# A change to a kernel

A Trainium2 kernel in Tile. Each change is traced through the code before it is run; then its result is given, and at the end why.

## The kernel

This version passes the check below. Parts that the changes do not touch are left out, as marked.

~~~python
import collections
import itertools
import math
from contextlib import ExitStack
import concourse.bass as bass
import concourse.tile as tile
from concourse import mybir
from concourse.bass import ds
from concourse.masks import make_identity
from concourse._compat import with_exitstack
F32 = mybir.dt.float32
BF16 = mybir.dt.bfloat16
F32R = mybir.dt.float32r
F16 = mybir.dt.float16
I32 = mybir.dt.int32
I16 = mybir.dt.int16
AF = mybir.ActivationFunctionType
OP = mybir.AluOpType
AX = mybir.AxisListType
DVE = mybir.EngineType.DVE
SP = mybir.EngineType.SP
ACT = mybir.EngineType.Activation
P = 128
FAR = 16383
LN_EPS = 1e-5
TOP_K = 2
CAPACITY_FACTOR = 1.25
PE = mybir.EngineType.PE
POOL = mybir.EngineType.Pool
# ... lines 30 to 48 left out
):
    nc = tc.nc
    N, D = x.shape
    (E,) = src.shape
    NE, _, FF = w1.shape
    NT = -(-N // P)
    ND = D // P
    NF = FF // P
    NCH = -(-E // P)
    NSB = -(-NCH // P)
    NPAD = NT * P
    NC = -(-NPAD // (2 * P))
    NPR = NC * P
    PK = 2 * NT
    TB = 7
    WP = 5
    WE = 512
# ... lines 66 to 70 left out
    whole = [(0, WE)] * WP
    assert NT % TB == 0 and D == 2 * P and N % 2 == 0 and PK <= P and E >= WE and NC % WP == 0
    NB_T = NT // TB
    QT = 4
    GC = 36
    GE = GC * P
    NQ = 14
    NGT = (NT - 4) * QT // (NQ + QT)
    NDT = NT - NGT
    G0 = NDT - 1 - -(-NGT * NQ // QT)
    GM = -(-GC // NQ)
    assert E >= GE and NQ > QT and G0 >= 2
    const = ctx.enter_context(tc.tile_pool(name="const", bufs=1))
    big = ctx.enter_context(tc.tile_pool(name="big", bufs=1))
    main = ExitStack()
    wide = main.enter_context(tc.tile_pool(name="wide", bufs=1))
    ap = main.enter_context(tc.tile_pool(name="ap", bufs=1))
    slots = main.enter_context(tc.tile_pool(name="slots", bufs=1))
    op2 = main.enter_context(tc.tile_pool(name="oh", bufs=2))
    dram = ctx.enter_context(tc.tile_pool(name="dram", bufs=1, space=bass.MemoryType.DRAM))
    def rows_of(i):
        return min(P, N - i * P)
    def node_rows(i):
        r = rows_of(i)
        return [(0, i * P, r)] + ([(r, 0, P - r)] if r < P else [])
    def bcast_row(pool, v, name, eng):
        t = pool.tile([P, v.shape[0]], F32, name=name)
        eng.dma_start(out=t, in_=v.partition_broadcast(P))
        return t
    NW = NC // WP
    WA = 3
    WN = WP * P
    WT = 2 * WN // P
    HG = 16
    def unit():
        return op2.tile([P, HG * (P + PK) // 2], F32, name="unit")
    assert HG * (P + PK) // 2 >= WP * P * 2 <= TB * D and NB_T % 2 == 1 and WN % P == 0
    SLOT = [0, 1, 2, 3, 4, 6, 5]
    HK = NT // 2
    assert NT == 2 * HK + 1
    dinv = big.tile([P, NT], F32, name="dinv")
    rs = big.tile([P, NT], F32, name="rs")
    sc = big.tile([P, NT], F32, name="sc")
    bad_i = big.tile([P, 1], I32, name="bad_i")
    mean2 = big.tile([P, NT], F32, name="mean2")
    rstd2 = big.tile([P, NT], F32, name="rstd2")
    hs_d = dram.tile([NPAD, D], F32, name="hs_d")
    hl_d = dram.tile([NPAD, 2 * D], F32, name="hl_d")
    tot = big.tile([P, 4], F32, name="tot")
    g_src = big.tile([P, NGT, GC], I32, name="g_src")
    g_dst = big.tile([P, NGT, GC], I32, name="g_dst")
    g_neg = g_dst.bitcast(F32)
    g_first = big.tile([P, NGT], F32, name="g_first")
    g_before = big.tile([P, NGT], F32, name="g_before")
    g_part = big.tile([P, 1], F32, name="g_part")
    deg = big.tile([P, NT], F32, name="deg")
    g_at = big.tile([P, NGT], I32, name="g_at")
    x1_d = dram.tile([NPAD, D], F32, name="x1_d")
    hp2 = [None] * NB_T
    pk_d = dram.tile([NSB * P * P, 2], F32, name="pk_d")
    ident_r = const.tile([P, P], F32R, name="ident_r")
    ident = ident_r.bitcast(F32)
    ident_b = const.tile([P, P], BF16, name="ident_b")
    iota_f = const.tile([P, P], F32, name="iota_f")
    ones = const.tile([P, P], F32, name="ones")
    acc = const.tile([P, D], F32, name="acc")
    back = const.tile([P, NE], F32, name="back")
    iota2 = wide.tile([P, P, 2], BF16, name="iota2")
    keyT = wide.tile([P, NPR], BF16, name="keyT")
    loT = wide.tile([P, NPR], BF16, name="loT")
    early = ap.tile([P, NT * P], F32, name="early", tag="a1")
    room = [0]
    def in_early(words, dtype):
        room[0] += words
        return early[:, room[0] - words : room[0]].bitcast(dtype)
    hk = []
    def h_room(i):
        t = ap.tile([P, NT * P], F32, name="hk", tag=f"a{i}")
        hk.append((i * HK, HK, t[:, : HK * D].rearrange("p (t d) -> p t d", d=D)))
    h_room(0)
    hk2 = wide.tile([P, 1, D], F32, name="hk2")
    def h_at(n, m=1):
        i = min(n // HK, 2)
        return hk[i][2][:, n - i * HK : n - i * HK + m, :]
    order = ExitStack()
    order.enter_context(tc.manual_schedule(engines={PE, DVE, ACT, SP, POOL}))
    with ExitStack() as ph:
        ep = ph.enter_context(tc.tile_pool(name="ep", bufs=1))
        wp = ph.enter_context(tc.tile_pool(name="wp", bufs=1))
        xt_ = ph.enter_context(tc.tile_pool(name="xt_", bufs=2))
        ps_t = ph.enter_context(tc.tile_pool(name="ps_t", bufs=2, space=bass.MemoryType.PSUM))
        ps_h = ph.enter_context(tc.tile_pool(name="ps_h", bufs=2, space=bass.MemoryType.PSUM))
        ps_k = ph.enter_context(tc.tile_pool(name="ps_k", bufs=1, space=bass.MemoryType.PSUM))
        ps_c = ph.enter_context(tc.tile_pool(name="ps_c", bufs=1, space=bass.MemoryType.PSUM))
# ... lines 165 to 167 left out
        edges = slots.tile([P, 2, NSB, P], I32, name="edges", tag="s1")
# ... lines 169 to 188 left out
        def x_room(i):
            if i % 2 == 0:
                x_two[0] = slots.tile([P, 2, TB, D], F32, name="xb", tag=f"s{2 + i // 2}")
            xbs[i] = x_two[0][:, i % 2]
            if i == NB_T - 1:
                xbs[NB_T] = x_two[0][:, 1].rearrange("p t d -> p (t d)")
        def x_load(i, held=False):
            xb = xbs[i]
            if held:
# ... lines 198 to 207 left out
        w_sb = ep.tile([P, ND, D], F32, name="w_sb")
# ... lines 209 to 214 left out
        NG = NW * P
# ... lines 216 to 219 left out
        mean_m = ep.tile([P, P], F32, name="mean_m")
        nc.vector.memset(mean_m, 1.0 / D)
        ones_b = ep.tile([P, 1], BF16, name="ones_b")
        nc.vector.memset(ones_b, 1.0)
        ident_0 = ep.tile([P, P], F32, name="ident_0")
        make_identity(nc, ident_0)
        to_node = ep.tile([P, P // 2, 2], F32, name="to_node")
# ... lines 227 to 230 left out
        q_i = ep.tile([P, NC], I32, name="q_i")
# ... lines 232 to 240 left out
        gi = ep.tile([P, 2 * NGT + 1], I32, name="gi")
# ... lines 242 to 244 left out
        q_f = ep.tile([P, NC], F32, name="q_f")
        nc.vector.tensor_copy(q_f, q_i)
        q_a = ep.tile([P, NC], F32, name="q_a")
        nc.vector.tensor_scalar(q_a, q_f, -1.0, 0.5, op0=OP.mult, op1=OP.add)
        q_n = ep.tile([P, NC], F32, name="q_n")
# ... lines 250 to 258 left out
        base = ep.tile([P, NW, WP], F32, name="base")
# ... lines 260 to 264 left out
        none = ep.tile([P, NC], F32, name="none")
        nc.vector.tensor_scalar(none, q_f, float(N), float(WE), op0=OP.is_ge, op1=OP.mult)
# ... lines 267 to 269 left out
        pw = ps_h.tile([P, 2, D], F32, name="p")
# ... lines 271 to 275 left out
        pcnt = ps_c.tile([P, P], F32, name="pcnt")
        s_f = ep.tile([P, NSB], F32, name="s_f")
# ... lines 278 to 289 left out
        st_f = ep.tile([P, NW], F32, name="st_f")
        st_i = ep.tile([P, NW], I32, name="st_i")
        st_a = ep.tile([P, NW, WP], F32, name="st_a")
# ... lines 293 to 295 left out
        pk = slots.tile([P, NSB, P, 2], F32, name="pk", tag="s0")
# ... lines 297 to 316 left out
        NH = -(-NT // 2)
        def h_step(m, between):
            if m < NH:
                nt = min(2, NT - 2 * m)
                pt = ps_t.tile([P, 2, ND, P], F32, name="pt")
# ... lines 322 to 327 left out
                xT = xt_.tile([P, 2, ND, P], F32, name="xT")
# ... lines 329 to 331 left out
            if m > 0:
                nt, xT = turned.pop(m - 1)
                p = ps_h.tile([P, 2, D], F32, name="p")
# ... lines 335 to 342 left out
        def h_some(n, between=lambda: None):
            for m in itertools.islice(steps, n):
                h_step(m, between)
                n -= 1
            return n == 0
        st = ep.tile([P, NT, 6], F32, name="st")
        def x_stats(i):
            for t in range(TB):
                nc.vector.bn_stats(st[:, i * TB + t, :], xbs[i][:, t, :])
        r_f = ep.tile([P, NC], F32, name="r_f")
        r_i = ep.tile([P, NC], I32, name="r_i")
# ... lines 354 to 407 left out
        ev = slots.tile([P, NW, WT, 2, P // 2], BF16, name="ev", tag=f"s{NB_T - 1}")
        kts, pkts = {}, {}
        def keys(w):
            key = kts[w] = wp.tile([P, WP, P], BF16, name="key")
            s = slice(w * WP, (w + 1) * WP)
            nc.vector.tensor_tensor(
                key, runs[w][:, :, :, 0], q_n[:, s].unsqueeze(2).to_broadcast([P, WP, P]),
                OP.subtract,
            )
        def turn_keys(w):
            key = kts.pop(w)
            lo = runs[w].rearrange("p j e f -> p j (e f)").bitcast(BF16)
            lo = lo.rearrange("p j (e f) -> p j e f", f=4)
            pks = [ps_k.tile([P, WP, P], BF16, name=f"pk{i}") for i in range(2)]
            for j in range(WP):
                nc.tensor.transpose(pks[0][:, j, :], key[:, j, :], ident_b)
            for j in range(WP):
                nc.tensor.transpose(pks[1][:, j, :], lo[:, j, :, 3], ident_b)
            pkts[w] = pks
        def keep_keys(w):
            for v, pk_ in zip((keyT, loT), pkts.pop(w)):
                nc.scalar.copy(
                    v[:, w * WN : (w + 1) * WN].rearrange("s (p j) -> s p j", j=WP),
                    pk_.rearrange("s j p -> s p j"),
                )
        def key_hots(w):
            for k in range(2):
                nc.vector.tensor_scalar(
                    ev[:, w, :, k, :],
                    keyT[:, w * WN : (w + 1) * WN].rearrange("s (t q) -> s t q", q=P // 2),
                    float((k + 1) * NT), None, op0=OP.is_lt,
                )
# ... lines 440 to 442 left out
        dm = ep.tile([P, NT], F32, name="dm")
        va = ep.tile([P, NT], F32, name="va")
        def x_rstd(b0, b1):
            t = slice(b0 * TB, b1 * TB)
            nc.vector.tensor_tensor(dm[:, t], st[:, t, 1], st[:, t, 4], OP.subtract)
            nc.vector.tensor_tensor(va[:, t], st[:, t, 2], st[:, t, 5], OP.add)
            nc.vector.scalar_tensor_tensor(
                dm[:, t], dm[:, t], 0.25, dm[:, t], op0=OP.mult, op1=OP.mult
            )
            nc.vector.scalar_tensor_tensor(
                va[:, t], va[:, t], 1.0 / D, dm[:, t], op0=OP.mult, op1=OP.add
            )
            nc.vector.tensor_scalar(va[:, t], va[:, t], LN_EPS, None, op0=OP.add)
        def x_root(f0, f1):
            t = slice(f0 * TB, f1 * TB)
            nc.scalar.activation(rs[:, t], va[:, t], AF.Sqrt)
        both = ep.tile([P, NT], F32, name="both")
        pdeg, pnode = (pcnt[:, NW + k * NT : NW + (k + 1) * NT] for k in range(2))
        def degrees(w):
            t0, t1 = w * WT, min((w + 1) * WT, NT)
            for n in range(t0, t1):
                nc.tensor.matmul(
                    pdeg[:, n : n + 1], ev[:, w, n - t0].rearrange("s k q -> s (k q)"), ones_b,
                    start=True, stop=True, skip_group_check=True,
                )
        def of_window(w):
            return slice(w * WT, min((w + 1) * WT, NT))
        def keep_both(w):
            nc.scalar.copy(both[:, of_window(w)], pdeg[:, of_window(w)])
        def by_node(w):
            nc.tensor.matmul(
                pnode[:, of_window(w)], to_node.rearrange("p q j -> p (q j)"),
                both[:, of_window(w)], start=True, stop=True, skip_group_check=True,
            )
        def add_own(w):
            nc.vector.tensor_scalar(
                deg[:, of_window(w)], pnode[:, of_window(w)], 1.0, None, op0=OP.add
            )
        def root(w):
            nc.scalar.activation(dinv[:, of_window(w)], deg[:, of_window(w)], AF.Sqrt)
        def scales(w):
            t = of_window(w)
            nc.vector.tensor_tensor(sc[:, t], rs[:, t], dinv[:, t], OP.mult)
            nc.vector.reciprocal(sc[:, t], sc[:, t])
            nc.vector.reciprocal(dinv[:, t], dinv[:, t])
        left = [min(TB, NT - i * TB) for i in range(NB_T)]
        def part_of(n):
            i, t = divmod(n, TB)
            if hp2[i] is None:
                hp2[i] = slots.tile([P, TB, 2, D], F32R, name=f"hp{i}", tag=f"s{SLOT[i]}")
            return i, [hp2[i][:, t, k, :] for k in range(2)], h_at(n)[:, 0, :], sc[:, n : n + 1]
        def high(n):
            _, (hi, _), h, s = part_of(n)
            nc.scalar.activation(hi, h, AF.Copy, scale=s)
        def low(n):
            i, (hi, lo), h, s = part_of(n)
            nc.vector.scalar_tensor_tensor(
                lo, h, s, hi.bitcast(F32), op0=OP.mult, op1=OP.subtract
            )
            left[i] -= 1
            if left[i] == 0:
                nc.sync.dma_start(
                    out=hl_d[i * TB * P : (i + 1) * TB * P, :]
                    .rearrange("(t p) d -> p t d", p=P),
                    in_=hp2[i].rearrange("p t k d -> p t (k d)").bitcast(F32),
                )
        ns = iter(range(NT))
        def some_parts(k):
            for n in itertools.islice(ns, k):
                high(n)
                low(n)
        h_some(2)
        search(0)
        h_some(2)
        x_load(3, True)
        search(1)
        x_stats(0)
# ... lines 520 to 522 left out
        h_some(2)
        x_load(4, True)
        search(3)
        x_stats(2)
# ... lines 527 to 551 left out
        def run(todo):
            for f, *a in todo:
                f(*a)
        lows = []
        late_act[10].append((x_load, 5, True))
        late_act[13].append((x_load, 6, True))
        for m in steps:
            run(pe[m])
# ... lines 560 to 569 left out
    with main:
        b_bc = bcast_row(wide, gnn_b, "b_bc", nc.sync)
        a_bc = bcast_row(wide, prelu_a, "a_bc", nc.sync)
        br_bc = bcast_row(const, br, "br_bc", nc.sync)
        wr_sb = const.tile([P, ND, NE], F32, name="wr_sb")
        nc.sync.dma_start(out=wr_sb, in_=wr.rearrange("(k p) e -> p k e", p=P))
        np_ = main.enter_context(tc.tile_pool(name="np", bufs=3))
        sp_ = main.enter_context(tc.tile_pool(name="sp", bufs=2))
        gp = main.enter_context(tc.tile_pool(name="gp", bufs=6))
        og = main.enter_context(tc.tile_pool(name="og", bufs=2))
        ps_g = main.enter_context(tc.tile_pool(name="ps_g", bufs=1, space=bass.MemoryType.PSUM))
        ps_a = main.enter_context(tc.tile_pool(name="ps_a", bufs=4, space=bass.MemoryType.PSUM))
        ps_o = main.enter_context(tc.tile_pool(name="ps_o", bufs=3, space=bass.MemoryType.PSUM))
        BG = 4
        NBG = P // 2 // BG
        NHG = P // 2 // HG
        NBH = HG // BG
        tiles, pouts, xs, x1s = {}, {}, {}, {}
        def counts(n, b):
            if n >= NDT:
                return
            if b == 0:
                tiles[n] = ap.tile([P, NT, P], F32R, name="a_t", tag=f"a{n % 2}")
            pa = ps_a.tile([P, BG, 2, NT], F32, name="pa")
            for i in range(BG):
                w = n * (P // 2) + b * BG + i
                oh_lo, oh_key = ohs[w // HG]
                q, t = divmod(w % HG, 2)
                nc.tensor.matmul(
                    pa[:, i].rearrange("p j h -> p (j h)"), oh_lo[:, q, :, t],
                    oh_key[:, q, :, t], start=True, stop=True,
                )
            nc.scalar.copy(
# ... lines 603 to 605 left out
        def own(n):
            a = tiles[n][:, n, :]
            nc.vector.tensor_tensor(a, a.bitcast(F32), ident, OP.add)
        def sums(n, h0, h1):
            if h0 == 0:
                pouts[n] = ps_o.tile([P, 2, D], F32, name="po")
            for h in range(h0, h1):
                g = (n + 1 + h) % NT
                nc.tensor.matmul(
                    pouts[n].rearrange("p k d -> p (k d)"), tiles[n][:, g, :],
                    hp2[g // TB][:, g % TB].rearrange("p k d -> p (k d)"),
                    start=(h == 0), stop=(h == NT - 1),
                )
        def load(n, name="xs"):
            xs[n] = np_.tile([P, D], F32, name=name, bufs=3 if name == "xs" else 1)
            for p0, r0, r in node_rows(n):
                nc.sync.dma_start(out=xs[n][p0 : p0 + r, :], in_=x[r0 : r0 + r, :])
        def node(n):
            x1 = sp_.tile([P, D], F32, name="x1")
            x1s[n] = x1
            for k, add in ((0, b_bc), (1, x1)):
                nc.vector.scalar_tensor_tensor(
                    x1, pouts[n][:, k, :], dinv[:, n : n + 1], add, op0=OP.mult, op1=OP.add
                )
            low = sp_.tile([P, D], F32, name="low")
            nc.vector.scalar_tensor_tensor(low, x1, 0.0, a_bc, op0=OP.min, op1=OP.mult)
            nc.vector.scalar_tensor_tensor(x1, x1, 0.0, low, op0=OP.max, op1=OP.add)
            nc.vector.tensor_tensor(x1, x1, xs.pop(n), OP.add)
            nc.sync.dma_start(out=x1_d[n * P : (n + 1) * P, :], in_=x1)
        def stat(n):
            x1 = x1s.pop(n)
            st = np_.tile([P, 6], F32, name="st2")
            mv = np_.tile([P, 2], F32, name="mv2")
            nc.vector.bn_stats(st, x1)
            nc.vector.bn_aggr(mv, st)
            r = rows_of(n)
            nc.vector.tensor_copy(mean2[:r, n : n + 1], mv[:r, 0:1])
            rs = rstd2[:, n : n + 1]
            nc.vector.tensor_scalar(rs[:r], mv[:r, 1:2], LN_EPS, None, op0=OP.add)
            nc.scalar.activation(rs[:r], rs[:r], AF.Sqrt)
            nc.vector.reciprocal(rs[:r], rs[:r])
            nc.vector.scalar_tensor_tensor(
                acc[:r], x1[:r], rs[:r], acc[:r], op0=OP.mult, op1=OP.add
            )
        def g_edges(g):
            if g >= NGT:
                return
            for v, t in ((src, g_src), (dst, g_dst)):
                nc.gpsimd.indirect_dma_start(
                    out=t[:, g, :], out_offset=None, in_=v.rearrange("(e o) -> e o", o=1),
                    in_offset=bass.IndirectOffsetOnAxis(ap=g_at[:, g : g + 1], axis=0),
                )
        def g_less(g):
            if g >= NGT:
                return
            nc.vector.scalar_tensor_tensor(
                g_neg[:, g, :], g_dst[:, g, :], -1.0,
                g_first[:, g : g + 1].to_broadcast([P, GC]), op0=OP.mult, op1=OP.add,
            )
        def g_check():
            least = np_.tile([P, 1], F32, name="least", bufs=1)
            nc.vector.tensor_reduce(least, keyT, AX.X, OP.min)
            nc.vector.tensor_scalar(tot[:, 1:2], least, 0.0, None, op0=OP.is_lt)
            some = sp_.tile([P, D], F32, name="low").bitcast(BF16)[:, : NGT * GC]
# ... lines 670 to 674 left out
            nc.vector.tensor_reduce(tot[:, 2:3], some, AX.X, OP.add)
            nc.vector.tensor_tensor(tot[:, 2:3], tot[:, 3:4], tot[:, 2:3], OP.subtract)
            pt = ps_o.tile([P, 2, D], F32, name="po")[:, 0, :3]
            nc.tensor.matmul(pt, ones, tot[:, :3], start=True, stop=True)
            bad_f = np_.tile([P, 3], F32, name="bad_f", bufs=1)
            nc.vector.tensor_scalar(
# ... lines 681 to 691 left out
        def fetch(n):
            for j in itertools.islice(g_put, n):
                if j < NGT * GC:
                    g_rows[j] = gp.tile([P, 2 * D], F32R, name="rows")
                    nc.gpsimd.indirect_dma_start(
                        out=g_rows[j], out_offset=None, in_=hl_d,
                        in_offset=bass.IndirectOffsetOnAxis(
                            ap=g_src[:, j // GC, j % GC : j % GC + 1], axis=0
                        ),
                    )
        def g_chunks(q):
            g, r = divmod(q, NQ)
            return g, range(r * GC // NQ, (r + 1) * GC // NQ) if 0 <= g < NGT else ()
        def g_hot(q):
            g, chunks = g_chunks(q)
            if not chunks:
                return
            oh = g_hots[q] = og.tile([P, GM, P], F32R, name="oh_g")
            for i, c in enumerate(chunks):
                nc.scalar.activation(oh[:, i, :], iota_f, AF.Abs, bias=g_neg[:, g, c : c + 1])
            oh = oh[:, : len(chunks), :]
            nc.scalar.activation(oh, oh.bitcast(F32), AF.Relu, scale=-1.0, bias=1.0)
        def g_sums(q):
            g, chunks = g_chunks(q)
            if not chunks:
                return
            n = NDT + g
            if chunks[0] == 0:
                pouts[n] = ps_g.tile([P, 2, D], F32, name="pg")
                nc.tensor.matmul(
                    pouts[n].rearrange("p k d -> p (k d)"), ident_r,
                    hp2[n // TB][:, n % TB].rearrange("p k d -> p (k d)"),
                    start=True, stop=False,
                )
            oh = g_hots.pop(q)
            for i, c in enumerate(chunks):
                nc.tensor.matmul(
                    pouts[n].rearrange("p k d -> p (k d)"), oh[:, i, :],
                    g_rows.pop(g * GC + c), start=False, stop=(c == GC - 1),
                )
            fetch(len(chunks))
        for n in range(3):
            load(n)
        def counts_of(n, c):
            for b in range(NBH):
                counts(n, c * NBH + b)
# ... lines 738 to 745 left out
        pto = ps_o.tile([P, 2, D], F32, name="po")
        nc.tensor.matmul(pto[:NT, 0, :P], deg, ones, start=True, stop=True)
        tto = sp_.tile([P, D], F32, name="low")[:, :P]
        nc.scalar.copy(tto[:NT], pto[:NT, 0, :P])
# ... lines 750 to 760 left out
        sums(0, summed, NT - 8)
        nc.tensor.matmul(pto[:, 1, :NGT], tto[:NT], g_before[:NT], start=True, stop=True)
        g_s = sp_.tile([P, D], F32, name="x1")[:, :NGT]
        nc.vector.tensor_tensor(g_s, pto[:, 1, :NGT], g_first, OP.subtract)
        nc.vector.tensor_scalar(g_s, g_s, 0.0, float(E - GE), op0=OP.max, op1=OP.min)
        nc.vector.tensor_scalar(g_at, g_s, g_part, None, op0=OP.add)
# ... lines 767 to 779 left out
        for n in range(1, NDT):
            for c in range(NHG):
# ... lines 782 to 788 left out
                done += NDT - 1
                if since == 0 and NDT <= done < NT:
                    node(done)
                if c == 1 and n > 0:
                    node(n - 1)
                    if n + 2 < NDT:
                        load(n + 2)
                if c == 2:
                    own(n)
                if since == 2 and NDT <= done < NT:
                    stat(done)
                if since == NQ - QT and NDT - 1 <= done < NT - 1:
                    load(done + 1, "xg")
                if c == 3 and n > 0:
                    stat(n - 1)
                g_sums(q)
                if since == 1 and q > 0:
                    g_edges(q // NQ + 3)
                if since == 9 and q > 0:
                    g_less(q // NQ + 3)
            if n == max(G0 - 2, 1):
# ... lines 810 to 817 left out
        if since < 2:
            stat(done)
        stat(NDT - 1)
        order.close()
    TN = 4
    AH = 3
    rest = NT % TN or TN
    groups = [(0, rest)] + [(t0, TN) for t0 in range(rest, NT, TN)]
    late = ctx.enter_context(tc.tile_pool(name="late", bufs=1))
    hp = ctx.enter_context(tc.tile_pool(name="hp", bufs=2))
    xp = ctx.enter_context(tc.tile_pool(name="xp", bufs=AH + 4))
    w1_sb = late.tile([P, TOP_K, ND, FF], F32, name="w1_sb")
    w2_sb = late.tile([P, TOP_K, NF, D], F32, name="w2_sb")
    b1_sb = late.tile([P, TOP_K, NF], F32, name="b1_sb")
    b2_sb = late.tile([P, D], F32, name="b2_sb")
    b2_t = late.tile([P, TOP_K, D], F32, name="b2_t")
    topw = late.tile([P, TOP_K], F32, name="topw")
    topi_i = late.tile([P, TOP_K], I32, name="topi_i")
    b1_r = late.tile([NE * NF, P], F32, name="b1_r")
    b1T = late.tile([P, NE * NF], F32, name="b1T")
    ahead = {}
    def take(i):
        yt = xp.tile([P, TN, D], F32, name="yt")
        xt = xp.tile([P, TN, D], F32, name="xt")
        xT = hp.tile([P, ND, TN * P], F32, name="xT2", bufs=AH + 2)
        ahead[i] = yt, xT, xt
        fill(i)
    def fill(i):
        t0, nt = groups[i]
        nc.sync.dma_start(
            out=ahead[i][2][:, :nt, :],
            in_=x1_d[t0 * P : (t0 + nt) * P, :].rearrange("(t p) d -> p t d", p=P),
        )
    def turn(i, ps_x, eng):
        t0, nt = groups[i]
        yt, xT, xt = ahead[i]
        px = ps_x.tile([P, ND, TN, P], F32, name="px")
        for t in range(nt):
            n = t0 + t
            eng.tensor_scalar(
                yt[:, t, :], xt[:, t, :], mean2[:, n : n + 1], rstd2[:, n : n + 1],
                op0=OP.subtract, op1=OP.mult,
            )
            for k in range(ND):
                nc.tensor.transpose(px[:, k, t, :], yt[:, t, k * P : (k + 1) * P], ident)
        for k in range(ND):
            nc.scalar.copy(xT[:, k, : nt * P], px[:, k, :nt, :].rearrange("p t e -> p (t e)"))
    def biases(i):
        _, nt = groups[i]
        yt, _, xt = ahead[i]
        nc.gpsimd.tensor_tensor(
            yt[:, :nt, :], yt[:, :nt, :], b2_sb.unsqueeze(1).to_broadcast([P, nt, D]), OP.add
        )
        nc.gpsimd.tensor_tensor(
            xt[:, :nt, :], xt[:, :nt, :], beta_bc.unsqueeze(1).to_broadcast([P, nt, D]), OP.add
        )
    with ExitStack() as ph:
        ph.enter_context(tc.manual_schedule(engines={PE, DVE, ACT, SP, POOL}))
        ps_x = ph.enter_context(tc.tile_pool(name="ps_x", bufs=2, space=bass.MemoryType.PSUM))
        nc.scalar.dma_start(out=b1_r, in_=b1.rearrange("e (f p) -> (e f) p", p=P))
        gamma_bc = bcast_row(late, gamma, "gamma_bc", nc.scalar)
        beta_bc = bcast_row(late, beta, "beta_bc", nc.scalar)
        for i in range(AH):
            take(i)
        def route(rp, ps_r, beside, turns):
            junk = rp.tile([P, NT], F32, name="junk")
            mrs = rp.tile([P, 1], F32, name="mrs")
# ... lines 885 to 887 left out
            acc_c = rp.tile([P, D], F32, name="acc_c")
            nc.vector.tensor_scalar(acc_c, acc, mrs, None, op0=OP.subtract)
            pm = ps_r.tile([P, ND], F32, name="pm")
            for k in range(ND):
                nc.tensor.matmul(
                    pm[:, k : k + 1], acc_c[:, k * P : (k + 1) * P], ones[:, 0:1],
                    start=True, stop=True,
                )
            mean_b = rp.tile([P, ND, P], F32, name="mean_b")
            nc.vector.tensor_copy(mean_b, pm.unsqueeze(2).to_broadcast([P, ND, P]))
            plog = ps_r.tile([P, NE], F32, name="plog")
            for k in range(ND):
                nc.tensor.matmul(
                    plog, mean_b[:, k, :], wr_sb[:, k, :], start=(k == 0), stop=(k == ND - 1)
                )
            beside()
            def col(name):
                return rp.tile([P, 1], F32, name=name)
            def row(name):
                return rp.tile([P, NE], F32, name=name)
            neg, ex, rw, m1, s1 = row("neg"), row("ex"), row("rw"), col("m1"), col("s1")
            nc.vector.scalar_tensor_tensor(
                neg, plog, -1.0 / N, br_bc, op0=OP.mult, op1=OP.subtract
            )
            nc.vector.tensor_reduce(m1, neg, AX.X, OP.min)
            nc.scalar.activation(ex, neg, AF.Exp, bias=m1, scale=-1.0, accum_out=s1)
            capacity = float(math.ceil(N * CAPACITY_FACTOR / NE))
            nc.vector.reciprocal(s1, s1)
            nc.vector.tensor_scalar(rw, ex, s1, capacity / N, op0=OP.mult, op1=OP.min)
            m2, m2n, s2 = col("m2"), col("m2n"), col("s2")
            nc.vector.tensor_reduce(m2, rw, AX.X, OP.max)
            nc.vector.tensor_scalar(m2n, m2, -1.0, None, op0=OP.mult)
            nc.scalar.activation(ex, rw, AF.Exp, bias=m2n, accum_out=s2)
            nc.vector.reciprocal(s2, s2)
            nc.vector.tensor_scalar(rw, ex, s2, None, op0=OP.mult)
            turns()
            pick = row("pick")
            first = [col("i0"), col("i1")]
            for k in range(TOP_K):
                nc.vector.tensor_reduce(topw[:, k : k + 1], rw, AX.X, OP.max)
                nc.vector.scalar_tensor_tensor(
# ... lines 929 to 934 left out
                )
                if k + 1 < TOP_K:
                    nc.vector.tensor_scalar(
                        pick, back, first[k], -2.0, op0=OP.is_equal, op1=OP.mult
                    )
                    nc.vector.tensor_tensor(rw, rw, pick, OP.add)
        def weights(col):
            for k, eng, et in ((0, nc.sync, SP), (1, nc.scalar, ACT)):
                e = nc.values_load(
                    topi_i[0:1, k : k + 1], engines=[et], min_val=0, max_val=NE - 1
# ... lines 945 to 948 left out
                eng.dma_start(
                    out=w2_sb[:, k], in_=w2[ds(e, 1)].rearrange("o (c p) f -> p (o c) f", p=P)
                )
                eng.dma_start(
                    out=b2_t[:, k], in_=b2[ds(e, 1)].rearrange("o d -> (o d)").partition_broadcast(P)
                )
            for k in range(TOP_K):
                e = nc.values_load(
                    topi_i[0:1, k : k + 1], engines=[DVE], min_val=0, max_val=NE - 1
                )
                nc.vector.tensor_copy(b1_sb[:, k], b1T[:, ds(e * NF, NF)])
            wn, s3 = col("wn"), col("s3")
            nc.vector.tensor_scalar(wn, topw[:, 0:1], -1.0, None, op0=OP.mult)
            nc.scalar.activation(topw, topw, AF.Exp, bias=wn, accum_out=s3)
            nc.vector.reciprocal(s3, s3)
            nc.vector.tensor_scalar(topw, topw, s3, None, op0=OP.mult)
        def otherwise():
            with tc.For_i(0, bad), ExitStack() as ph:
                fp = ph.enter_context(tc.tile_pool(name="fp", bufs=1))
                ps_f = ph.enter_context(tc.tile_pool(name="ps_f", bufs=1, space=bass.MemoryType.PSUM))
                NCF = E // P
                left = E - NCF * P
                NTF = N // P
                deg_f = fp.tile([P, NT], F32, name="deg_f")
                nc.vector.memset(deg_f, 1.0)
                wf = fp.tile([P, ND, D], F32, name="wf")
                nc.sync.dma_start(out=wf, in_=gnn_w.rearrange("(k p) n -> p k n", p=P))
                bf = bcast_row(fp, gnn_b, "bf", nc.sync)
                af = bcast_row(fp, prelu_a, "af", nc.sync)
                total = fp.tile([P, NT, D], F32, name="total")
                def of_chunk(v, c, pad, name):
                    t = fp.tile([P, 1], I32, name=name)
                    if c is None:
                        nc.vector.memset(t, pad)
                        nc.sync.dma_start(
                            out=t[:left, :], in_=v[NCF * P : E].rearrange("(p o) -> p o", o=1)
                        )
                    else:
                        nc.sync.dma_start(
                            out=t,
                            in_=v[: NCF * P].rearrange("(c p) -> p c", p=P)[:, ds(c, 1)],
                        )
                    return t
                def degrees(c):
                    d_i = of_chunk(dst, c, FAR, "d_i")
                    h_i = fp.tile([P, 1], I32, name="h_i")
                    nc.vector.tensor_scalar(h_i, d_i, 7, None, op0=OP.arith_shift_right)
                    l_i = fp.tile([P, 1], I32, name="l_i")
                    nc.vector.tensor_scalar(l_i, d_i, P - 1, None, op0=OP.bitwise_and)
                    hl_f = fp.tile([P, 2], F32, name="hl_f")
                    nc.vector.tensor_copy(hl_f[:, 0:1], h_i)
                    nc.vector.tensor_copy(hl_f[:, 1:2], l_i)
                    oh_h = fp.tile([P, NT], F32, name="oh_h")
                    nc.vector.tensor_scalar(oh_h, iota_f[:, :NT], hl_f[:, 0:1], None, op0=OP.is_equal)
                    oh_l = fp.tile([P, P], F32, name="oh_l")
                    nc.vector.tensor_scalar(oh_l, iota_f, hl_f[:, 1:2], None, op0=OP.is_equal)
                    pd = ps_f.tile([P, D], F32, name="pg")[:, :NT]
                    nc.tensor.matmul(pd, oh_l, oh_h, start=True, stop=True)
                    nc.vector.tensor_tensor(deg_f, deg_f, pd, OP.add)
                def tile_of(v, t):
                    if t is None:
                        return v[NTF * P : min(N, v.shape[0]), :]
                    return (
                        v[: NTF * P, :].rearrange("(t p) d -> p t d", p=P)[:, ds(t, 1), :]
                        .rearrange("p o d -> p (o d)")
                    )
                def col(v, t):
                    return v[:, NTF:] if t is None else v[:, ds(t, 1)]
                def layernorm_of(v, mean, rstd):
                    st = fp.tile([P, 6], F32, name="st_o")
                    mv = fp.tile([P, 2], F32, name="mv_o")
                    nc.vector.bn_stats(st, v)
                    nc.vector.bn_aggr(mv, st)
                    nc.vector.tensor_copy(mean, mv[:, 0:1])
                    nc.vector.tensor_scalar(rstd, mv[:, 1:2], LN_EPS, None, op0=OP.add)
                    nc.scalar.activation(rstd, rstd, AF.Sqrt)
                    nc.vector.reciprocal(rstd, rstd)
                def x_of(t):
                    xo = fp.tile([P, D], F32, name="xo")
                    if t is None:
                        nc.vector.memset(xo, 0.0)
                        nc.sync.dma_start(out=xo[: N - NTF * P, :], in_=tile_of(x, t))
                    else:
                        nc.sync.dma_start(out=xo, in_=tile_of(x, t))
                    return xo
                def scaled_h(t):
                    xo = x_of(t)
                    mo = fp.tile([P, 1], F32, name="mo")
                    ro = fp.tile([P, 1], F32, name="ro")
                    layernorm_of(xo, mo, ro)
                    nc.vector.tensor_scalar(xo, xo, mo, ro, op0=OP.subtract, op1=OP.mult)
                    pt = ps_f.tile([P, ND, P], F32, name="pt_o")
                    for k in range(ND):
                        nc.tensor.transpose(pt[:, k, :], xo[:, k * P : (k + 1) * P], ident)
                    xT = fp.tile([P, ND, P], F32, name="xT_o")
                    nc.vector.tensor_copy(xT, pt)
                    ph_ = ps_f.tile([P, D], F32, name="pg")
                    for k in range(ND):
                        nc.tensor.matmul(
                            ph_, xT[:, k, :], wf[:, k, :], start=(k == 0), stop=(k == ND - 1)
                        )
                    ho = fp.tile([P, D], F32, name="ho")
# ... lines 1051 to 1055 left out
                    if t is None:
                        nc.sync.dma_start(out=hs_d[NTF * P :, :], in_=ho)
                    else:
                        nc.sync.dma_start(out=tile_of(hs_d, t), in_=ho)
                def messages(c):
                    s_i2 = of_chunk(src, c, 0, "s_i2")
                    d_i2 = of_chunk(dst, c, FAR, "d_i2")
                    g_f = fp.tile([P, D], F32, name="g_f")
# ... lines 1064 to 1067 left out
                    d_f = fp.tile([P, 1], F32, name="d_f")
                    nc.vector.tensor_copy(d_f, d_i2)
                    with tc.For_i(0, NT) as t:
                        oh_d = fp.tile([P, P], F32, name="oh_d")
                        nc.vector.tensor_scalar(oh_d, iota_f, d_f, None, op0=OP.is_equal)
                        nc.vector.tensor_scalar(d_f, d_f, float(P), None, op0=OP.subtract)
                        pg = ps_f.tile([P, D], F32, name="pg")
                        nc.tensor.matmul(pg, oh_d, g_f, start=True, stop=True)
                        at = total[:, ds(t, 1), :].rearrange("p o d -> p (o d)")
                        nc.vector.tensor_tensor(at, at, pg, OP.add)
                def first_out(t):
# ... lines 1079 to 1082 left out
                    vo = fp.tile([P, D], F32, name="vo")
# ... lines 1084 to 1086 left out
                    lo = fp.tile([P, D], F32, name="lo_o")
# ... lines 1088 to 1090 left out
                    mo = fp.tile([P, 1], F32, name="mo2")
                    ro = fp.tile([P, 1], F32, name="ro2")
                    layernorm_of(vo, mo, ro)
                    r = P if t is not None else N - NTF * P
                    nc.vector.tensor_copy(col(mean2, t)[:r], mo[:r])
                    nc.vector.tensor_copy(col(rstd2, t)[:r], ro[:r])
# ... lines 1097 to 1099 left out
                    if t is None:
                        nc.sync.dma_start(out=x1_d[NTF * P :, :], in_=vo)
                    else:
                        nc.sync.dma_start(out=tile_of(x1_d, t), in_=vo)
                def over(n, some, rest_):
                    with tc.For_i(0, n) as i:
                        some(i)
                    if rest_:
                        some(None)
                over(NCF, degrees, left)
                nc.scalar.activation(deg_f, deg_f, AF.Sqrt)
                nc.vector.reciprocal(dinv, deg_f)
                over(NTF, scaled_h, NTF < NT)
                over(NCF, messages, left)
# ... lines 1114 to 1120 left out
        with ExitStack() as once:
            rp = once.enter_context(tc.tile_pool(name="rp", bufs=1))
            ps_r = once.enter_context(
                tc.tile_pool(name="ps_r", bufs=1, space=bass.MemoryType.PSUM)
            )
            dry = rp.tile([P, 1], F32, name="dry")
            nc.scalar.activation(dry, rstd2[:, NDT - 1 : NDT], AF.Exp, scale=0.0)
            def beside():
                pb1 = ps_r.tile([P, NE * NF], F32, name="pb1")
                nc.tensor.transpose(pb1, b1_r, ident[: NE * NF, : NE * NF])
                nc.scalar.copy(b1T, pb1)
            def turns():
                for i in range(AH - 1):
                    turn(i, ps_x, nc.gpsimd)
            route(rp, ps_r, beside, turns)
        otherwise()
        with ExitStack() as once:
            wp = once.enter_context(tc.tile_pool(name="wp", bufs=1))
            weights(lambda name: wp.tile([P, 1], F32, name=name))
            turn(AH - 1, ps_x, nc.gpsimd)
        for k in range(TOP_K):
            wk = topw[:, k : k + 1]
            if k == 0:
                nc.vector.tensor_scalar(b2_sb, b2_t[:, k], wk, None, op0=OP.mult)
            else:
                nc.vector.scalar_tensor_tensor(
                    b2_sb, b2_t[:, k], wk, b2_sb, op0=OP.mult, op1=OP.add
                )
        for k in range(TOP_K):
            nc.vector.tensor_scalar(
                w2_sb[:, k], w2_sb[:, k], topw[:, k : k + 1], None, op0=OP.mult
            )
        for i in range(AH):
            biases(i)
    with ExitStack() as ph:
        ph.enter_context(tc.manual_schedule(engines={PE, DVE, ACT, SP, POOL}))
        op_ = ph.enter_context(tc.tile_pool(name="op", bufs=3))
        ps_x = ph.enter_context(tc.tile_pool(name="ps_y", bufs=1, space=bass.MemoryType.PSUM))
        ps_1 = ph.enter_context(tc.tile_pool(name="ps_1", bufs=3, space=bass.MemoryType.PSUM))
        ps_2 = ph.enter_context(tc.tile_pool(name="ps_2", bufs=3, space=bass.MemoryType.PSUM))
        hTs = {}
        def layer_1(i):
            t0, nt = groups[i]
            cols = min(nt * P, N - t0 * P)
            xT = ahead[i][1]
            hT = hTs[i] = hp.tile([P, TOP_K, NF, TN * P], F32, name="hT")
            for e in range(TOP_K):
                for f in range(NF):
                    p1 = ps_1.tile([P, TN * P], F32, name="p1")
                    for k in range(ND):
                        nc.tensor.matmul(
                            p1[:, :cols], w1_sb[:, e, k, f * P : (f + 1) * P],
                            xT[:, k, :cols], start=(k == 0), stop=(k == ND - 1),
                        )
                    nc.scalar.activation(
                        hT[:, e, f, :cols], p1[:, :cols], AF.Gelu, bias=b1_sb[:, e, f : f + 1]
                    )
        def layer_2(i):
            t0, nt = groups[i]
            yt, _, xt = ahead.pop(i)
            hT = hTs.pop(i)
            st = op_.tile([P, TN, 6], F32, name="st3")
            mv = op_.tile([P, TN, 2], F32, name="mv3")
            rs = op_.tile([P, TN], F32, name="rs3")
            for t in range(nt):
                n = t0 + t
                r = rows_of(n)
                p2 = ps_2.tile([P, D], F32, name="p2")
                for e in range(TOP_K):
                    for f in range(NF):
                        nc.tensor.matmul(
                            p2[:r], hT[:, e, f, t * P : t * P + r], w2_sb[:, e, f, :],
                            start=(e == 0 and f == 0), stop=(e == TOP_K - 1 and f == NF - 1),
                        )
                y = yt[:r, t, :]
                nc.vector.tensor_tensor(y, y, p2[:r], OP.add)
                nc.vector.bn_stats(st[:r, t, :], y)
                nc.vector.bn_aggr(mv[:r, t, :], st[:r, t, :])
                rt = rs[:r, t : t + 1]
                nc.vector.tensor_scalar(rt, mv[:r, t, 1:2], LN_EPS, None, op0=OP.add)
                nc.scalar.activation(rt, rt, AF.Sqrt)
                nc.vector.scalar_tensor_tensor(
                    y, y, mv[:r, t, 0:1], gamma_bc[:r], op0=OP.subtract, op1=OP.mult
                )
                nc.vector.reciprocal(rt, rt)
                nc.vector.scalar_tensor_tensor(
                    y, y, rt, xt[:r, t, :], op0=OP.mult, op1=OP.add
                )
                nc.sync.dma_start(out=out[n * P : n * P + r, :], in_=y)
        take(AH)
        layer_1(0)
        for i in range(len(groups)):
            if i + 1 < len(groups):
                layer_1(i + 1)
            if i + AH < len(groups):
                turn(i + AH, ps_x, nc.vector)
                biases(i + AH)
            if i + AH + 1 < len(groups):
                take(i + AH + 1)
            layer_2(i)
_INS = [
    "x", "src", "dst", "L0_gnn_W", "L0_gnn_b", "L0_gnn_prelu_a", "L0_ffn_Wr", "L0_ffn_br",
    "L0_ffn_W1", "L0_ffn_b1", "L0_ffn_W2", "L0_ffn_b2", "L0_ffn_gamma", "L0_ffn_beta",
]
def kernel(**inputs):
    import numpy as _np
    import concourse.bacc as _bacc
    import concourse.tile as _tile
    from concourse import mybir as _mybir
    from concourse.bass_utils import run_bass_kernel_spmd as _run
    nc = _bacc.Bacc("TRN2", target_bir_lowering=False, num_devices=1)
    arrays, args = {}, []
    for name in _INS:
        a = _np.ascontiguousarray(inputs[name])
        arrays[f"in_{name}_dram"] = a
        args.append(
            nc.dram_tensor(
# ... lines 1238 to 1241 left out
    args.append(
        nc.dram_tensor("out_0_dram", x.shape, _mybir.dt.from_np(x.dtype), kind="ExternalOutput").ap()
# ... lines 1244 to 1246 left out
    r = _run(nc, [arrays], core_ids=[0])
    return r.results[0]["out_0_dram"]
~~~

## The check

Each version is built for the chip and then run in the instruction-level simulator with its race detector on. The run must end, and the outputs must be finite and agree with the reference within bounds. A version can fail by a data race, a semaphore race, a deadlock, NaN or inf, wrong values, a read of memory that it has not written, or a refusal by the build. The simulator fills memory that was never written with NaN and refuses most reads of bytes that still belong to an earlier tile. Tile gives a tile its slot at its first write; tiles of one tag take their slots in the order in which the code first writes them, while other ready work may be reordered; a deadlock over slots is found when the kernel is built.

## Change 1, to the kernel above

~~~diff
--- before.py
+++ after.py
@@ -833,6 +833,7 @@
     b2_t = late.tile([P, TOP_K, D], F32, name="b2_t")
     topw = late.tile([P, TOP_K], F32, name="topw")
     topi_i = late.tile([P, TOP_K], I32, name="topi_i")
+    HF, HD, HT = NF // 2, D // 2, TN // 2
     b1_r = late.tile([NE * NF, P], F32, name="b1_r")
     b1T = late.tile([P, NE * NF], F32, name="b1T")
     ahead = {}
@@ -1158,6 +1159,15 @@
         ps_x = ph.enter_context(tc.tile_pool(name="ps_y", bufs=1, space=bass.MemoryType.PSUM))
         ps_1 = ph.enter_context(tc.tile_pool(name="ps_1", bufs=3, space=bass.MemoryType.PSUM))
         ps_2 = ph.enter_context(tc.tile_pool(name="ps_2", bufs=3, space=bass.MemoryType.PSUM))
+        cp = ph.enter_context(tc.tile_pool(name="cp", bufs=1))
+        w2_t = cp.tile([P, 4, TOP_K, HF, HD], F32, name="w2_t")
+        h_s = cp.tile([P, 4, TOP_K, HF, HT * P], F32, name="h_s")
+        b11, b12 = w2_sb[:, :, :HF, :HD], w2_sb[:, :, :HF, HD:]
+        b21, b22 = w2_sb[:, :, HF:, :HD], w2_sb[:, :, HF:, HD:]
+        for k, p, q in (
+            (0, b12, b11), (1, b22, w2_t[:, 0]), (2, b22, b12), (3, b21, w2_t[:, 1]),
+        ):
+            nc.vector.tensor_tensor(w2_t[:, k], p, q, OP.subtract)
         hTs = {}
         def layer_1(i):
             t0, nt = groups[i]
@@ -1175,6 +1185,38 @@
                     nc.scalar.activation(
                         hT[:, e, f, :cols], p1[:, :cols], AF.Gelu, bias=b1_sb[:, e, f : f + 1]
                     )
+        def whole(i):
+            t0, nt = groups[i]
+            return nt == TN and (t0 + nt) * P <= N
+        def quarters(v):
+            c = HT * P
+            return v[:, :, :HF, :c], v[:, :, HF:, :c], v[:, :, :HF, c:], v[:, :, HF:, c:]
+        def combine(i):
+            if not whole(i):
+                return
+            a11, a12, a21, a22 = quarters(hTs[i])
+            for k, p, q, op in (
+                (0, a21, a22, OP.add), (1, h_s[:, 0], a11, OP.subtract),
+                (2, a11, a21, OP.subtract), (3, a12, h_s[:, 1], OP.subtract),
+            ):
+                nc.vector.tensor_tensor(h_s[:, k], p, q, op)
+        def norm(i, t, st, mv, rs, yt, xt):
+            n = groups[i][0] + t
+            r = rows_of(n)
+            y = yt[:r, t, :]
+            nc.vector.bn_stats(st[:r, t, :], y)
+            nc.vector.bn_aggr(mv[:r, t, :], st[:r, t, :])
+            rt = rs[:r, t : t + 1]
+            nc.vector.tensor_scalar(rt, mv[:r, t, 1:2], LN_EPS, None, op0=OP.add)
+            nc.scalar.activation(rt, rt, AF.Sqrt)
+            nc.vector.scalar_tensor_tensor(
+                y, y, mv[:r, t, 0:1], gamma_bc[:r], op0=OP.subtract, op1=OP.mult
+            )
+            nc.vector.reciprocal(rt, rt)
+            nc.vector.scalar_tensor_tensor(
+                y, y, rt, xt[:r, t, :], op0=OP.mult, op1=OP.add
+            )
+            nc.sync.dma_start(out=out[n * P : n * P + r, :], in_=y)
         def layer_2(i):
             t0, nt = groups[i]
             yt, _, xt = ahead.pop(i)
@@ -1182,36 +1224,65 @@
             st = op_.tile([P, TN, 6], F32, name="st3")
             mv = op_.tile([P, TN, 2], F32, name="mv3")
             rs = op_.tile([P, TN], F32, name="rs3")
-            for t in range(nt):
-                n = t0 + t
-                r = rows_of(n)
-                p2 = ps_2.tile([P, D], F32, name="p2")
-                for e in range(TOP_K):
-                    for f in range(NF):
-                        nc.tensor.matmul(
-                            p2[:r], hT[:, e, f, t * P : t * P + r], w2_sb[:, e, f, :],
-                            start=(e == 0 and f == 0), stop=(e == TOP_K - 1 and f == NF - 1),
-                        )
-                y = yt[:r, t, :]
-                nc.vector.tensor_tensor(y, y, p2[:r], OP.add)
-                nc.vector.bn_stats(st[:r, t, :], y)
-                nc.vector.bn_aggr(mv[:r, t, :], st[:r, t, :])
-                rt = rs[:r, t : t + 1]
-                nc.vector.tensor_scalar(rt, mv[:r, t, 1:2], LN_EPS, None, op0=OP.add)
-                nc.scalar.activation(rt, rt, AF.Sqrt)
-                nc.vector.scalar_tensor_tensor(
-                    y, y, mv[:r, t, 0:1], gamma_bc[:r], op0=OP.subtract, op1=OP.mult
-                )
-                nc.vector.reciprocal(rt, rt)
-                nc.vector.scalar_tensor_tensor(
-                    y, y, rt, xt[:r, t, :], op0=OP.mult, op1=OP.add
-                )
-                nc.sync.dma_start(out=out[n * P : n * P + r, :], in_=y)
+            of_norm = st, mv, rs, yt, xt
+            if not whole(i):
+                for t in range(nt):
+                    r = rows_of(t0 + t)
+                    p2 = ps_2.tile([P, 2 * D], F32, name="p2")[:, :D]
+                    for e in range(TOP_K):
+                        for f in range(NF):
+                            nc.tensor.matmul(
+                                p2[:r], hT[:, e, f, t * P : t * P + r], w2_sb[:, e, f, :],
+                                start=(e == 0 and f == 0),
+                                stop=(e == TOP_K - 1 and f == NF - 1),
+                            )
+                    y = yt[:r, t, :]
+                    nc.vector.tensor_tensor(y, y, p2[:r], OP.add)
+                    norm(i, t, *of_norm)
+                return
+            a11, a12, a21, a22 = quarters(hT)
+            y11, y12 = yt[:, :HT, :HD], yt[:, :HT, HD:]
+            y21, y22 = yt[:, HT:, :HD], yt[:, HT:, HD:]
+            pX, pY, pZ = (
+                ps_2.tile([P, 2 * D], F32, name="p2")[:, :D].rearrange("p (t d) -> p t d", d=HD)
+                for _ in range(3)
+            )
+            def product(p, a, b, start):
+                for t in range(HT):
+                    for e in range(TOP_K):
+                        for f in range(HF):
+                            nc.tensor.matmul(
+                                p[:, t], a[:, e, f, t * P : (t + 1) * P], b[:, e, f, :],
+                                start=start and t + e + f == 0,
+                                stop=(e == TOP_K - 1 and f == HF - 1),
+                                skip_group_check=True,
+                            )
+            def add(y, p):
+                nc.vector.tensor_tensor(y, y, p, OP.add)
+            product(pX, a11, b11, True)
+            product(pY, h_s[:, 0], w2_t[:, 0], True)
+            add(y11, pX)
+            product(pX, h_s[:, 1], w2_t[:, 1], False)
+            add(y22, pY)
+            product(pZ, a12, b21, True)
+            add(y12, pX)
+            product(pX, h_s[:, 2], w2_t[:, 2], False)
+            add(y11, pZ)
+            product(pY, h_s[:, 3], b22, False)
+            add(y22, pX)
+            product(pX, a22, w2_t[:, 3], False)
+            add(y12, pY)
+            for t in range(HT):
+                norm(i, t, *of_norm)
+            add(y21, pX)
+            for t in range(HT, TN):
+                norm(i, t, *of_norm)
         take(AH)
         layer_1(0)
         for i in range(len(groups)):
             if i + 1 < len(groups):
                 layer_1(i + 1)
+            combine(i)
             if i + AH < len(groups):
                 turn(i + AH, ps_x, nc.vector)
                 biases(i + AH)
~~~

### Trace

1. The diff, hunk by hunk.
- Hunk 1 defines `HF, HD, HT`. `D == 2 * P` gives HD = 128, and TN = 4 gives HT = 2.
- Hunk 2 adds SBUF pool `cp` (bufs=1) with `w2_t` and `h_s`, four quarter views of `w2_sb`, and four DVE subtractions into `w2_t`.
- Hunk 3 adds `whole`, `quarters`, `combine` (four DVE ops into `h_s`) and `norm`, the old tail moved out.
- Hunk 4 keeps the old path for partial groups with `p2` widened to `[P, 2 * D]`. Whole groups run seven products in three `p2` tiles and seven adds into `yt`.
- The last lines call `combine(i)` after `layer_1(i + 1)`.

2. Shapes. `NT % TB == 0`, odd `NB_T` and `PK <= P` make NT an odd multiple of 7 up to 64. `SLOT` has seven entries and `x_load` runs to 6, which points to NT = 49: NC = 25, and 25 % 5 == 0 agrees. Then rest = 1, group 0 is one tile and takes the old path, and groups 1 to 12 have four tiles. Group 12 is whole only if N = 6272. FF is not printed, so NF and its evenness cannot be read off.

3. Does the algebra give the product? With A = quarters of `hT` (rows are nodes, columns are f) and B = quarters of `w2_sb`:
- `h_s`: S1 = a21 + a22, S2 = S1 − a11, S3 = a11 − a21, S4 = a12 − S2.
- `w2_t`: T1 = b12 − b11, T2 = b22 − T1, T3 = b22 − b12, and slot 3 = b21 − T2.
- `quarters` returns `[:HF, :c]`, `[HF:, :c]`, `[:HF, c:]`, `[HF:, c:]`, so a12 is first nodes with second f half, which pairs with `b21 = w2_sb[:, :, HF:, :HD]`.

A scalar test: a = (1, 2; 3, 5), b = (7, 11; 13, 17), so C = (33, 45; 86, 118). S = 8, 7, −2, −5. T = 4, 13, 6, and slot 3 = 0. To avoid that zero take b21 = 14: C = (35, 45; 91, 118), slot 3 = 1.
- pX = 7, y11 += 7. pY = 8·4 = 32.
- pX = 7 + 7·13 = 98. y22 += 32. pZ = 2·14 = 28. y12 += 98.
- pX = 98 − 2·6 = 86. y11 = 7 + 28 = 35.
- pY = 32 − 5·17 = −53. y22 = 32 + 86 = 118.
- pX = 86 + 5·1 = 91. y12 = 98 − 53 = 45. y21 = 91.

All four entries match. Slot 3 carries the sign that lets the last product be added.

4. Do the written-bits allow this accumulation? `[P, 2 * D]` fp32 is 2048 bytes, one bank; the view uses columns 0 to 255, t = 0 in 0 to 127 and t = 1 in 128 to 255. `start=start and t + e + f == 0` sets the flag on the first matmul only. The Trainium skill, "PSUM — Partial Sum Buffer", states that this flag clears the bits of the whole bank on the quadrants written, that an unflagged matmul overwrites where the bit is clear, that the last-matmul flag leaves the bits set, and that a synchronised read in mid-group is allowed. Each output has 128 partitions, so all four quadrants clear. The first matmul of t = 1 finds clear bits and overwrites. The later `False` products find set bits in both halves and add. pX, pY and pZ are live together in separate banks, so the start of pY or pZ leaves pX alone.

5. PSUM space. `px` is 2·4·128·4 = 4096 bytes, two banks; `ps_1` takes three and `ps_2` three. The total is eight, as before, since the 1 KiB `p2` was already padded to a bank.

6. Can three live `p2` tiles in three slots deadlock? First writes come as pX, pY, pZ. In group 1, pX and pY take free slots, and pZ takes the third or the one that group 0 released. In a middle group, pX(i+1) needs a slot from group i. pZ(i) is released after `add(y11, pZ)`, pY(i) after `add(y12, pY)`, pX(i) after `add(y21, pX)`. All three adds stand earlier in the code than the new matmuls and depend on nothing later. No cycle arises.

7. Are mid-group reads ordered? `add(y11, pX)` reads pX, then `product(pX, h_s[:, 1], ...)` writes it: a write after read on one tile, tracked by Tile. The same holds for `add(y22, pY)` before the second pY product and for the two further pX reads. Every engine runs in code order under the manual schedule and each dependency points backwards in the code.

8. Is `h_s` with one buffer overwritten too soon? Trip 1 runs `layer_1(2)`, `combine(1)`, `turn(4)`, `biases(4)`, `take(5)`, `layer_2(1)`. `combine(2)` comes after all of `layer_2(1)`'s matmuls in the code, so its writes wait for those reads. Inside `combine`, slot 1 reads slot 0 and slot 3 reads slot 1, each written earlier in the same call. `combine(0)` returns at once and group 0 never reads `h_s`. `hTs[i]` is still present, as `layer_2(i)` pops it later.

9. Who writes the bytes newly read? For a whole group `cols` = 512, so `layer_1` fills `hT` for all e and f. `w2_t` is built from `w2_sb` after the `topw` scaling of the previous block. `yt` is filled by `turn` and `biases`. `norm` for t = 0, 1 follows both adds into y11 and both into y12; for t = 2, 3 it follows both y22 adds and the y21 add. A partial last group reads only `:r` columns, as before.

10. Operands. Each `add` has one PSUM input, with shape `[P, 2, 128]` on both sides. The `combine` and `w2_t` operands are partition plus three free dims, all from partition 0. Matmul weights are 128 columns and the moving size is 128.

11. SBUF growth. Per partition `w2_t` is 2·NF KiB and `h_s` 4·NF KiB. The pools printed hold `xp` 7·2·4 = 56 KiB, `xT2` 5·4 = 20 KiB, `hT` 8·NF, `w1_sb` and `w2_sb` 2·NF each, and about 12 KiB of small tiles. The sum is near 88 + 18·NF KiB against about 208. NF = 4 gives 160 and fits; NF = 8 gives 232 and does not. The passing kernel has 88 + 12·NF in this phase, 184 at NF = 8. Its fallback also holds `total`, 49 KiB, in pool `fp` while `late` is open. With every `hp` and `xp` slot reserved, NF = 8 would give 233 there, which exceeds the limit, so NF is at most about 5. An even NF then fits.

12. Weighing. The algebra, the written-bits, the slots and the orderings close, and fp32 rounding grows only modestly. The riskiest new access is the t = 1 half written without a start flag, closed by `start=start and t + e + f == 0` clearing the whole bank. The open points are the unprinted FF and the SBUF total. The forecast is a pass.

Verdict before the run: it passes the check (chance of passing: 77 in 100).

### Result

The version passed the check. It also gave the right result on a Trainium2 chip.

## Why change 1 passed

A near version read memory that it had not written, or went out of bounds:

~~~text
RuntimeError: Attempt to read data for sbuf tensor hT_13150 (id: 1237) accessed memory that's potentially conflicting with
  - hT_12857 (line 1176, id: 1229)
~~~

From that version to this one:

~~~diff
--- before.py
+++ after.py
@@ -1186,9 +1186,12 @@
                         hT[:, e, f, :cols], p1[:, :cols], AF.Gelu, bias=b1_sb[:, e, f : f + 1]
                     )
+        def whole(i):
+            t0, nt = groups[i]
+            return nt == TN and (t0 + nt) * P <= N
         def quarters(v):
             c = HT * P
             return v[:, :, :HF, :c], v[:, :, HF:, :c], v[:, :, :HF, c:], v[:, :, HF:, c:]
         def combine(i):
-            if groups[i][1] < TN:
+            if not whole(i):
                 return
             a11, a12, a21, a22 = quarters(hTs[i])
@@ -1223,8 +1226,8 @@
             rs = op_.tile([P, TN], F32, name="rs3")
             of_norm = st, mv, rs, yt, xt
-            if nt < TN:
+            if not whole(i):
                 for t in range(nt):
                     r = rows_of(t0 + t)
-                    p2 = ps_2.tile([P, D], F32, name="p2")
+                    p2 = ps_2.tile([P, 2 * D], F32, name="p2")[:, :D]
                     for e in range(TOP_K):
                         for f in range(NF):
@@ -1241,5 +1244,8 @@
             y11, y12 = yt[:, :HT, :HD], yt[:, :HT, HD:]
             y21, y22 = yt[:, HT:, :HD], yt[:, HT:, HD:]
-            pX, pY, pZ = (ps_2.tile([P, HT, HD], F32, name="p2") for _ in range(3))
+            pX, pY, pZ = (
+                ps_2.tile([P, 2 * D], F32, name="p2")[:, :D].rearrange("p (t d) -> p t d", d=HD)
+                for _ in range(3)
+            )
             def product(p, a, b, start):
                 for t in range(HT):
@@ -1248,5 +1254,5 @@
                             nc.tensor.matmul(
                                 p[:, t], a[:, e, f, t * P : (t + 1) * P], b[:, e, f, :],
-                                start=start and e == 0 and f == 0,
+                                start=start and t + e + f == 0,
                                 stop=(e == TOP_K - 1 and f == HF - 1),
                                 skip_group_check=True,
~~~

The seven-product path reads `hT` through `quarters`, whose views span all `TN * P` = 512 columns. `layer_1` writes only `hT[:, e, f, :cols]` with `cols = min(nt * P, N - t0 * P)`. A last group of four tiles whose final tile is short therefore has `cols` below 512. The rule comes from the code: the full-width path is safe only where `cols` is 512, which `whole` ensures with `nt == TN and (t0 + nt) * P <= N`. Other groups take the old path, reading `hT[:, e, f, t * P : t * P + r]`, the slice that protected the earlier kernel.

The near version tested only `groups[i][1] < TN` in `combine` and `nt < TN` in `layer_2`, so such a group went through `quarters`. The columns from `cols` upward were never written under the new tile, and with `hp` at `bufs=2` that slot held an earlier `hT`. The message names this pair: a read of `hT_13150` conflicting with `hT_12857`. It does not name the instruction. The likely reader is `combine`'s first op, `a21 + a22`, as both views cover columns 256 to 511. The refusal of such a read is the simulator's rule; what the near version does on a chip is not run.

The trace in hindsight. The forecast was right. Step 9 decided it: `cols` = 512 for a whole group, and a partial last group reads only `:r` columns. Step 12 ranked the unflagged t = 1 half as riskiest, while the near version stopped at the `hT` read. Step 2 inferred NT = 49 from asserts and `SLOT`, with N unprinted; the near version's message indicates that the last group is short. Step 11 rested on a guess: its bound on NF assumed that every `hp` and `xp` slot is reserved during the fallback, and FF is unprinted. The pass settles the SBUF fit, the split of NF into halves, the three `p2` slots and the rounding.

To carry over. When a new path reads a tile through fixed full-width views, compare them with the writer's clipped extent (here `:cols`) for the last group. The guard has to test the row count against N, not only the number of tiles in the group.
